# A change to a kernel

A Trainium2 kernel in raw Bass. Each change is traced through the code before it is run; then its result is given, and at the end why.

## The inputs

From the reference program:

~~~python
kernel_name = 'mk_gnn_ffn_d1_gnn_r8_639efb'
_drawn_inputs = setup_inputs
def setup_inputs(seed: int=0):
    np.random.seed(seed)
    _w = jnp.asarray
    def _rec_inputs():
        import jax
        import jax.numpy as jnp
        _gk = jax.random.key(seed)
        x = -0.000202 + 1 * jax.random.normal(jax.random.fold_in(_gk, 1), (6250, 256), jnp.float32)
        src = jax.random.randint(jax.random.fold_in(_gk, 2), (100000,), 0, 6250, jnp.int32)
        dst = jax.random.randint(jax.random.fold_in(_gk, 3), (100000,), 0, 6250, jnp.int32)
        _o = jnp.argsort(dst, stable=True)
        src = src[_o]
        dst = dst[_o]
        return (x, src, dst)
    x, src, dst = _rec_inputs()
    def _L0_gnn_setup():
        import jax, jax.numpy as jnp
        import numpy as np
        N_NODES = 3125
        N_EDGES = 50000
        D = 256
        key = jax.random.key(seed)
        k1, k2, k3, k4, k5 = jax.random.split(key, 5)
        feat = jax.random.normal(k1, (N_NODES, D), dtype=jnp.float32)
        src = jax.random.randint(k2, (N_EDGES,), 0, N_NODES, dtype=jnp.int32)
        dst = jax.random.randint(k3, (N_EDGES,), 0, N_NODES, dtype=jnp.int32)
        a = float(np.sqrt(6.0 / (D + D)))
        W1 = jax.random.uniform(k4, (D, D), minval=-a, maxval=a, dtype=jnp.float32)
        W2 = jax.random.uniform(k5, (D, D), minval=-a, maxval=a, dtype=jnp.float32)
        b = jnp.zeros((D,), dtype=jnp.float32)
        return {'feat': feat, 'W1': W1, 'W2': W2, 'b': b, 'src': src, 'dst': dst}
    _L0_gnn_all = _L0_gnn_setup()
    _L0_gnn_in = {k: v for k, v in _L0_gnn_all.items() if k in ('W1', 'W2', 'b')}
    del _L0_gnn_all
    def _L0_ffn_setup():
        import jax, jax.numpy as jnp
        import numpy as np
        C = 256
        HID = 1024
        E = 8
        TEMP = 1.0
        key = jax.random.key(seed)
        ks = jax.random.split(key, 7)
        x = jax.random.normal(ks[0], (8, 2048, C), dtype=jnp.float32)
        W1 = jax.random.normal(ks[1], (C, HID), dtype=jnp.float32) * 0.02
        b1 = jnp.zeros((HID,), dtype=jnp.float32)
        Wg = jax.random.normal(ks[2], (HID, E), dtype=jnp.float32) * 0.02
        bg = jnp.zeros((E,), dtype=jnp.float32)
        Wd = jax.random.normal(ks[3], (E, HID, C), dtype=jnp.float32) * 0.02
        bd = jnp.zeros((E, C), dtype=jnp.float32)
        return {'x': x, 'W1': W1, 'b1': b1, 'Wg': Wg, 'bg': bg, 'Wd': Wd, 'bd': bd}
    _L0_ffn_all = _L0_ffn_setup()
    _L0_ffn_in = {k: v for k, v in _L0_ffn_all.items() if k in ('W1', 'b1', 'Wg', 'bg', 'Wd', 'bd')}
    del _L0_ffn_all
    return {'x': x, 'src': src, 'dst': dst, 'L0_gnn_W1': _L0_gnn_in['W1'], 'L0_gnn_W2': _L0_gnn_in['W2'], 'L0_gnn_b': _L0_gnn_in['b'], 'L0_ffn_W1': _L0_ffn_in['W1'], 'L0_ffn_b1': _L0_ffn_in['b1'], 'L0_ffn_Wg': _L0_ffn_in['Wg'], 'L0_ffn_bg': _L0_ffn_in['bg'], 'L0_ffn_Wd': _L0_ffn_in['Wd'], 'L0_ffn_bd': _L0_ffn_in['bd']}
def setup_inputs(seed=0):
    import zlib
    import numpy as np
    out = dict(_drawn_inputs(seed))
    spreads = {'L0_gnn_b': (0.0, 0.8),
     'L0_ffn_b1': (0.0, 0.567),
     'L0_ffn_bg': (0.0, 0.394),
     'L0_ffn_bd': (0.0, 0.562)}
    factors = {'L0_gnn_W2': 3.847, 'L0_ffn_Wg': 2.843, 'L0_ffn_Wd': 3.247}
    for name, (base, spread) in spreads.items():
        noise = np.random.default_rng([zlib.crc32(name.encode()), seed]).standard_normal(out[name].shape)
        drawn = base * np.exp(spread * noise) if base else spread * noise
        out[name] = jnp.asarray(drawn.astype(out[name].dtype))
    for name, factor in factors.items():
        out[name] = (out[name] * factor).astype(out[name].dtype)
    return out
~~~

## The kernel

This version passes the check below. Parts that the changes do not touch are left out, as marked.

~~~python
from contextlib import ExitStack
import concourse.bass as bass
from concourse import mybir
F32 = mybir.dt.float32
BF16 = mybir.dt.bfloat16
F16 = mybir.dt.float16
I32 = mybir.dt.int32
ALU = mybir.AluOpType
ACT = mybir.ActivationFunctionType
AX = mybir.AxisListType
P = 128
N = 6250
D = 256
NE = 100000
HID = 1024
EX = 8
KD = D // P
KH = HID // P
NT = (N + P - 1) // P
LASTN = N - (NT - 1) * P
NLO = P
NHI = NT
HC = 4
ET = 4
GE = ET * P
NG = -(-NE // GE)
NET = NG * ET
WIN = 64
PER = 4
NI = NG // PER
LATE = 2
assert NI == NT and NI * PER == NG
# ... lines 33 to 36 left out
BR = NET // NB
# ... lines 38 to 40 left out
HT = NET // HC
# ... lines 42 to 44 left out
WI = EX * KH // WC
# ... lines 46 to 48 left out
GS = 2048.0
GC = 7
class Chain:
    def __init__(self, eng, sem):
        self.eng, self.sem, self.base, self.k = eng, sem, 0, 0
    def __call__(self, ins):
        ins.then_inc(self.sem, 1)
        self.k += 1
        self.eng.wait_ge(self.sem, self.base + self.k)
# ... lines 58 to 61 left out
def build(nc, x, src, dst, gnn_w1, gnn_w2, gnn_b, w1, b1, wg, bg, wd, bd, out):
    ctx = ExitStack()
    with ctx:
        ctx.enter_context(nc.allow_non_contiguous_dma("small transposed bias loads"))
        def sb(name, shape, dt=F32):
            return ctx.enter_context(nc.sbuf_tensor(name, shape, dt))
        def bank(name):
            return ctx.enter_context(nc.psum_tensor(name, [P, 512], F32))
        def sem(name):
            return ctx.enter_context(nc.semaphore(name))
        g_dram = nc.dram_tensor("g_scratch", (NT * P, 2 * D), F16, kind="Internal").ap()
        tok_dram = nc.dram_tensor("tok_scratch", (NT * P, 2 * D), F32, kind="Internal").ap()
        accT = sb("accT", [P, KD, ACCW])
# ... lines 75 to 81 stand in the diff
        hist_i = big[:, SO:SO + NET].bitcast(I32)
# ... lines 83 to 98 stand in the diff
        bg_sb = sb("bg_sb", [P, EX])
        src_idx = sb("src_idx", [P, NET], I32)
        dstf = sb("dstf", [P, NET + ET])
        cnt_row = sb("cnt_row", [1, ACCW], BF16)
        cnt_t = sb("cnt_t", [1, P])
        rel = sb("rel", [P, NET + ET])
        acc0 = accT[:, 0, :]
        acc1 = accT[:, 1, :]
        nat = lambda k: work[0:BR, k * NB * P:(k + 1) * NB * P]
        nat_i = [nat(k).bitcast(I32).rearrange("p (b c) -> p b c", b=NB) for k in (0, 1)]
# ... lines 109 to 115 stand in the diff
        ones = sb("ones", [P, P])
        row0 = sb("row0", [P, P])
        upper = sb("upper", [P, P], BF16)
        ones_h = sb("ones_h", [P, P], BF16)
        iota_i = sb("iota_i", [P, SW], I32)
        iota_f = sb("iota_f", [P, P])
        lo_c = sb("lo_c", [P, HT], BF16)
        hi_c = sb("hi_c", [P, HT], BF16)
# ... lines 124 to 129 left out
        idx = sb("idx", [P, PER, ET], I32)
        ones_f = sb("ones_f", [P, 1], F16)
        woh = sb("woh", [P, 2, ET, WIN], F16)
        ssum = sb("ssum", [P, NT])
        nmean = sb("nmean", [P, NT])
        ssq = sb("ssq", [P, NT])
        rstd = sb("rstd", [P, NT])
        nb = sb("nb", [P, NT])
        deg = sb("deg", [P, NT])
# ... lines 139 to 145 stand in the diff
        fu = sb("fu", [P, 2, D])
        lT = sb("lT", [P, 2 * KD, P])
        emb = sb("emb", [P, D])
# ... lines 149 to 155 stand in the diff
        ss = sb("ss", [P, 1])
        rn = sb("rn", [P, 1])
        nrm = sb("nrm", [P, 1])
        sd = sb("sd", [P, 1])
        eps_t = sb("eps_t", [P, 1])
# ... lines 161 to 168 left out
        scale = sb("scale", [P, 4])
        inv = sb("inv", [P, 2])
        ident_h = sb("ident_h", [P, P], F16)
        bd_sb = acc1[:, 0:EX * D]
        w1h = acc1[:, EX * D:EX * D + KD * HID].bitcast(F16).rearrange("p (a k n) -> p a k n", a=2, k=KD)
        hf = acc1[:, EX * D + KD * HID:EX * D + KD * HID + 2 * KH * P].rearrange("p (b n) -> p b n", b=2)
        bigh = big[:, :].bitcast(F16)
        xTh = xT[:, :, :, :].rearrange("p b k n -> p b (k n)").bitcast(F16)\
            .rearrange("p b (q n) -> p b q n", q=2 * KD)
# ... lines 178 to 214 left out
        bkC = bank("bkC")
# ... lines 216 to 218 left out
        bkL = bank("bkL")
        bkT2 = (bkT, bkL)
        bkY = (bkE, bkC)
        segc = [b[0:1, KD * WIN:(KD + 1) * WIN] for b in bkA]
        segp = [b[:, 0:KD * WIN].rearrange("p (h w) -> p h w", h=KD) for b in bkA]
# ... lines 224 to 233 stand in the diff
        slow_sum = sem("slow_sum"); slow_added = sem("slow_added")
        idx_in = [sem(f"idx_in{s}") for s in range(PER)]
        landed = [sem(f"landed{s}") for s in range(PER)]
        oh_ready = sem("oh_ready"); seg_done = sem("seg_done"); seg_added = sem("seg_added")
        xt_in = sem("xt_in"); fu_ready = sem("fu_ready"); fu_t = sem("fu_t"); l_ready = sem("l_ready")
        e_done = sem("e_done"); e_ready = sem("e_ready"); ss_ready = sem("ss_ready"); nrm_ready = sem("nrm_ready"); var_ready = sem("var_ready"); sd_ready = sem("sd_ready"); roots = sem("roots"); x2_ready = sem("x2_ready")
        xn_ready = sem("xn_ready"); xn_t = sem("xn_t"); xt_ready = sem("xt_ready")
        h_done = [sem("h_done0"), sem("h_done1")]; gelu_done = sem("gelu_done")
        lg_done = sem("lg_done"); lg_read = sem("lg_read"); tok_stored = sem("tok_stored"); wd_in = sem("wd_in"); bd_in = sem("bd_in")
        exp_in = sem("exp_in"); exp_done = sem("exp_done"); oneh_ready = sem("oneh_ready"); ranks = sem("ranks")
        pm_oh = sem("pm_oh"); pm_used = sem("pm_used"); slots_ready = sem("slots_ready")
        gi_in = [sem(f"gi_in{s}") for s in range(UN)]
        si_in = [sem(f"si_in{s}") for s in range(UN)]
        tok_in = [sem(f"tok_in{s}") for s in range(UN)]
        stored = [sem(f"stored{s}") for s in range(UN)]
        t2_done = sem("t2_done"); t2_read = sem("t2_read"); h2_done = sem("h2_done"); gelu2 = sem("gelu2")
        row_ready = sem("row_ready"); norm_hi = sem("norm_hi"); max_ready = sem("max_ready"); max_sum = sem("max_sum")
        scales_set = sem("scales_set"); wd_max = sem("wd_max"); wd_split = sem("wd_split"); w1_hi = sem("w1_hi")
        w1_split = sem("w1_split"); h_hi = sem("h_hi"); h_split = sem("h_split")
        y_done = sem("y_done"); y_read = sem("y_read"); o_ready = sem("o_ready"); slots_used = sem("slots_used")
        ticks = sem("ticks")
        def wait_count(eng, s, value):
            eng.wait_ge(s, value)
# ... lines 257 to 262 stand in the diff
        assert WD1 + WI < NI
        def edge_loop(eng, body, at_wd1=None):
            for i in range(SEG1):
                body(i)
            if at_wd1 is None:
                with eng.Fori(SEG1, NI) as i:
                    body(i)
            else:
                with eng.Fori(SEG1, WD1) as i:
                    body(i)
                at_wd1()
                with eng.Fori(WD1, NI) as i:
                    body(i)
        @block.sync
        def _(sp):
# ... lines 278 to 288 left out
                .then_inc(hist_in, 16)
            for c in range(6):
                sp.dma_start(xs[:, 8 * c:8 * c + 8, :],
                             x[8 * c * P:8 * (c + 1) * P, :].rearrange("(t p) d -> p t d", p=P)).then_inc(x_in, 16)
            sp.dma_start(xs[0:LASTN, NT - 1, :], x[(NT - 1) * P:N, :]).then_inc(x_in, 16)
# ... lines 294 to 300 stand in the diff
                with sp.Fori(0, NG) as n:
                    sp.wait_ge(slow_sum, n * NSW + 1)
                    sp.dma_start(idx[:, 0, :], src_idx[:, bass.ds(n * ET, ET)]).then_inc(slow_idx, 16)
                sp.wait_ge(slow_landed, NG * ET * 16)
# ... lines 305 to 311 stand in the diff
                for s in range(PER):
                    if not last:
                        sp.wait_ge(landed[s], (i + 1) * (ET * 16))
                        sp.dma_start(idx[:, s, :], src_idx[:, bass.ds((i + 1) * (PER * ET) + s * ET, ET)])\
                          .then_inc(idx_in[s], 16)
# ... lines 317 to 328 left out
            with sp.Fori(SEG1, SEG1 + WI) as i:
# ... lines 330 to 332 left out
            with sp.Fori(SEG1 + WI, NI - 1) as i:
# ... lines 334 to 341 left out
            sp.dma_start(bd_sb, bd.rearrange("e n -> (e n)").partition_broadcast(P)).then_inc(bd_in, 16)
# ... lines 343 to 353 left out
            with sp.Fori(1, NJ // UN) as u:
# ... lines 355 to 357 left out
        def _(pool):
            own = Chain(pool, pool_own)
# ... lines 360 to 362 left out
            pool.memset(xs[:, NT - 1, :], 0.0).then_inc(pads_set, 1)
            pool.memset(ones[:, :], 1.0).then_inc(consts, 1)
            own(pool.memset(ident[:, :], 0.0))
# ... lines 366 to 368 left out
            own(pool.memset(row0[:, :], 0.0))
            pool.memset(row0[0:1, :], 1.0).then_inc(consts, 1)
            pool.iota(lim_i[:, :], pattern=[[P, NI], [0, PER]], base=-P * (LATE - 1), channel_multiplier=0)\
# ... lines 372 to 374 left out
            own(pool.memset(upper[:, :], 1.0))
# ... lines 376 to 380 left out
            pool.memset(ones_f[:, :], 1.0).then_inc(consts, 1)
            pool.memset(zeros_h[:, :], 0.0).then_inc(consts, 1)
            wait_count(pool, sums_done, 1)
            pool.tensor_scalar(nmean[:, :], ssum[:, :], -1.0 / D, None, ALU.mult).then_inc(mean_ready, 1)
            pool.memset(cnt_row[:, :], 0.0)
# ... lines 386 to 392 stand in the diff
            general = pool.value_load(flag_i[0:1, 0:1], min_val=0, max_val=1)
            with pool.If(general != 0):
                with pool.Fori(0, NG) as n:
                    wait_count(pool, slow_idx, (n + 1) * 16)
                    wait_count(pool, slow_sum, n * NSW + 1)
                    for j in range(ET):
                        gather(0, j, slow_landed)
                wait_count(pool, slow_sum, NG * NSW + 1)
            def body(i):
                for s in range(PER):
                    wait_count(pool, idx_in[s], (i + 1) * 16)
                    if not (isinstance(i, int) and i == 0):
                        wait_count(pool, seg_done, i * PER + s - (PER - 1))
                    for j in range(ET):
                        gather(s, j, landed[s])
            body(0)
            with pool.Fori(1, NI) as i:
                body(i)
            wait_count(pool, l_ready, NT)
            w1_flat = w1_sb[:, :, :].rearrange("p k n -> p (k n)")
# ... lines 413 to 415 left out
            pool.tensor_scalar(w1_scaled, w1_flat, scale[:, 1:2], None, ALU.mult).then_inc(w1_hi, 1)
# ... lines 417 to 419 left out
            pool.tensor_tensor(w1_parts[:, 1, :], w1_scaled, w1_parts[:, 0, :], ALU.subtract).then_inc(w1_split, 1)
# ... lines 421 to 432 left out
            with pool.Fori(1, NJ // UN) as u:
                for s in range(UN):
                    scatter(u - 1, s)
                    fetch(u, s)
            for s in range(UN):
                scatter(NJ // UN - 1, s)
            for s in range(UN):
# ... lines 440 to 455 stand in the diff
                    act.wait_ge(act_own, q - NJUNK + 1)
                act.activation(junk[q % NJUNK], xs[:, t, :], **how).then_inc(act_own, 1)
            for t in range(NT):
                reduce_row(t, t, func=ACT.Copy, accum_out=ssum[:, t:t + 1])
            act.wait_ge(act_own, NT)
            act.sem_inc(sums_done, 1)
            act.wait_ge(mean_ready, 1)
            for t in range(NT):
# ... lines 464 to 481 stand in the diff
                    act.wait_ge(fu_t, t)
                at = bass.ds(t, 1)
                act.activation(fu[:, 0, :], xin[:, :], ACT.Identity, bias=nb[:, at], scale=rstd[:, at])
                act.activation(fu[:, 1, :], xin[:, :], ACT.Identity, bias=usb[:, at], scale=usc[:, at])\
                    .then_inc(fu_ready, 1)
            def tile_gelu(t, first):
                if not first:
                    act.wait_ge(lg_done, t)
                for c in range(KH):
# ... lines 491 to 493 left out
                    ins = act.activation(hT[:, c, :], bkH[b][:, (c % 4) * P:(c % 4 + 1) * P], ACT.Gelu,
                                         bias=b1_sb[:, c:c + 1])
                ins.then_inc(gelu_done, 1)
            def tile_norms(t):
# ... lines 498 to 502 left out
                act.activation(sd[:, :], mv[:, 1:2], ACT.Sqrt, bias=eps_t[:, :]).then_inc(sd_ready, 1)
                act.wait_ge(xn_t, t + 1)
                act.activation(xT[:, 0, :, :], bkL[:, 0:D].rearrange("p (k n) -> p k n", k=KD), ACT.Copy)\
                    .then_inc(xt_ready, 1)
            act.wait_ge(weights_in, 7 * 16)
# ... lines 508 to 526 left out
            def t_copy(j, s):
                act.wait_ge(t2_done, j + 1)
                act.activation(xTh[:, s % 2, :, :], bkT2[s % 2][:, :].rearrange("p (q n) -> p q n", q=2 * KD), ACT.Copy)\
                    .then_inc(t2_read, 1)
            def gelu_tile(j, s, first):
                for b in (0, 1):
# ... lines 533 to 536 left out
                    for c in range(4 * b, 4 * b + 4):
                        ins = act.activation(hf[:, s % 2, c * P:(c + 1) * P], hb[:, (c % 4) * P:(c % 4 + 1) * P],
                                             ACT.Gelu, bias=b1_sb[:, c:c + 1], scale=inv[:, 0:1])
                    ins.then_inc(gelu2, 1)
# ... lines 541 to 548 left out
            with act.Fori(1, NJ // UN - 1) as u:
# ... lines 550 to 552 left out
        def _(dve):
            own = Chain(dve, dve_own)
# ... lines 555 to 561 left out
            own(dve.tensor_scalar(part_i, hist_i, P - 1, None, ALU.bitwise_and))
            own(dve.tensor_copy(hist_lo, part_i))
            own(dve.tensor_scalar(part_i, hist_i, 7, None, ALU.arith_shift_right))
            own(dve.tensor_copy(hist_hi, part_i))
# ... lines 566 to 569 left out
            def table(banks, k, out_t, least):
                dve.wait_ge(tables_t, k + 1)
                dve.tensor_scalar(out_t[:, 0:H], banks[0][:, 0:H], least, None, ALU.max)
                own(dve.tensor_scalar(out_t[:, H:NET], banks[1][:, 0:NET - H], least, None, ALU.max))
            table((bkT, bkE), 0, src_idx, 0.0)
            table(bkH, 1, dstf, -1.0)
            dve.memset(rel[:, NET:NET + ET], -FAR)
            dve.sem_inc(dst_ready, 1)
            dve.wait_ge(base_bc, 1)
            own(dve.tensor_copy(basef[:, :], bkL[:, 0:NG]))
# ... lines 580 to 592 stand in the diff
                at, d = bass.ds(c * HT, HT), dstf[:, bass.ds(c * HT, HT)]
                rc, v, v2 = rel[:, at], viol[:, at], viol2[:, at]
                chunk_own(dve.tensor_tensor(rc.rearrange("p (n j) -> p n j", j=ET), d.rearrange("p (n j) -> p n j", j=ET),
                                            basef[:, bass.ds(c * (HT // ET), HT // ET)].unsqueeze(2)
                                            .to_broadcast([P, HT // ET, ET]), ALU.subtract))
                chunk_own(dve.tensor_scalar(v, rc, 0.0, None, ALU.is_lt))
# ... lines 599 to 604 stand in the diff
            own(dve.tensor_scalar(deg[:, :], bkC[:, 0:NT], 1.0, None, ALU.max))
            dve.wait_ge(ssq_done, 1)
            own(dve.tensor_scalar(ssq[:, :], ssq[:, :], 1.0 / D, EPS, ALU.mult, ALU.add))
            dve.sem_inc(deg_read, 1)
# ... lines 609 to 631 stand in the diff
            dve.tensor_copy(flag_i[:, :], small[0:1, 3:4])
            own(dve.tensor_scalar(rel[:, 0:NET], rel[:, 0:NET], small[:, 4:5], None, ALU.add))
# ... lines 634 to 640 stand in the diff
                SLOW_OWN = 4
                with dve.Fori(0, NG) as n:
                    with dve.Fori(0, NSW) as w:
                        slow.at((n * NSW + w) * SLOW_OWN)
                        slow(dve.tensor_copy(small[:, 1:2], iota_i[:, bass.ds(w, 1)]))
                        slow(dve.tensor_scalar(small[:, 1:2], small[:, 1:2], -float(SW), None, ALU.mult))
                        slow(dve.tensor_scalar(small[:, 4:8], dstf[:, bass.ds(n * ET, ET)], small[:, 1:2], None,
                                               ALU.add))
                        for j in range(ET):
                            ins = dve.tensor_scalar(slow_oh[:, j, :], slow_iota, small[:, 4 + j:5 + j], None,
                                                    ALU.is_equal)
                        ins.then_inc(slow_oh_ready, 1)
                        dve.wait_ge(slow_sum, n * NSW + w + 2)
                        for h in range(KD):
                            a = accT[:, h, bass.ds(w * SW, SW)]
                            ins = dve.tensor_tensor(a, bkA[h][:, :], a, ALU.add)
                        a = cnt_row[:, bass.ds(w * SW, SW)]
                        slow(dve.tensor_tensor(a, bkC[0:1, :], a, ALU.add))
                        dve.sem_inc(slow_added, 1)
                        assert slow.k == SLOW_OWN
            dve.sem_inc(acc_zero, 1)
            def windows(n, slot2):
                dve.tensor_tensor(woh[:, slot2, :, :], iota_f[:, 0:WIN].unsqueeze(1).to_broadcast([P, ET, WIN]),
                                  rel[:, bass.ds(n * ET, ET)].unsqueeze(2).to_broadcast([P, ET, WIN]),
                                  ALU.is_equal).then_inc(oh_ready, 1)
# ... lines 666 to 674 left out
            def piece0(t, first):
# ... lines 676 to 680 left out
                fT = bkT[:, 0:D].rearrange("p (k n) -> p k n", k=KD)
                uT = bkT[:, D:2 * D].rearrange("p (k n) -> p k n", k=KD)
                dve.tensor_tensor(lT[:, 0:KD, :], uT, g, ALU.add)
                dve.tensor_tensor(lT[:, KD:2 * KD, :], fT, g, ALU.mult).then_inc(l_ready, 1)
                dve.wait_ge(l_ready, t + 1)
            def piece1(t, first):
                dve.wait_ge(e_done, t + 1)
                loop_own(dve.tensor_scalar(reff[:, :], bkE[:, D:D + 1], 0.5, reffs[:, bass.ds(t, 1)], ALU.is_gt, ALU.mult))
                loop_own(dve.scalar_tensor_tensor(emb[:, :], bkE[:, 0:D], reff[:, :], gb_sb[:, :], ALU.mult, ALU.add))
# ... lines 690 to 693 left out
            def piece2(t, first):
# ... lines 695 to 707 left out
                xn, parts = emb2[:, :], xcat[:, D:2 * D].bitcast(F16)
                dve.tensor_scalar(xn, x2, mv[:, 0:1], rstd2[:, :], ALU.subtract, ALU.mult).then_inc(xn_ready, 1)
                dve.wait_ge(xn_ready, t + 1)
                dve.tensor_scalar(parts[:, 0:D], xn, GS, None, ALU.mult).then_inc(norm_hi, 1)
                dve.wait_ge(norm_hi, t + 1)
                dve.scalar_tensor_tensor(parts[:, D:2 * D], xn, GS, parts[:, 0:D], ALU.mult, ALU.subtract)\
                    .then_inc(row_ready, 1)
            def piece3(t, first):
                if not first:
                    dve.wait_ge(lg_done, t)
                    dve.tensor_tensor(logits[:, bass.ds(t - 1, 1), :], bkC[:, 0:EX].unsqueeze(1),
                                      bg_sb[:, :].unsqueeze(1), ALU.add).then_inc(lg_read, 1)
            PIECES = (piece0, piece1, piece2, piece3)
            OWN_EDGE, OWN_TILE = PER, 6
            def body(i):
                tile = not (isinstance(i, int) and i < LATE)
                loop_own.at(i * OWN_EDGE + (i - LATE) * OWN_TILE if tile else i * OWN_EDGE)
                for s in range(PER):
                    n = i * PER + s
# ... lines 727 to 733 left out
            def wd_max_piece(i):
                dve.wait_ge(wd_in, (i - WD0 + 1) * 16)
                dve.tensor_reduce(wmax[:, bass.ds(i - WD0, 1)], big[:, bass.ds((i - WD0) * (WC * D), WC * D)],
                                  AX.X, ALU.max, apply_absolute_value=True).then_inc(wd_max, 1)
            def set_scales():
                dve.wait_ge(wd_max, WI)
                dve.tensor_reduce(wsum[:, 0:1], wmax[:, :], AX.X, ALU.max)
                dve.tensor_reduce(wsum[:, 1:2], w1_sb[:, :, :].rearrange("p k n -> p (k n)"), AX.X, ALU.max,
                                  apply_absolute_value=True)
                dve.tensor_reduce(wsum[:, 2:3], b1_sb[:, :], AX.X, ALU.max, apply_absolute_value=True)\
                    .then_inc(max_ready, 1)
                dve.wait_ge(max_sum, 1)
                own(dve.tensor_scalar(bound[:, 0:3], bkT[:, 0:3], 1e-30, None, ALU.max))
                own(dve.scalar_tensor_tensor(bound[:, 3:4], bound[:, 1:2], float(D), bound[:, 2:3], ALU.mult, ALU.add))
                own(dve.tensor_scalar(pow2[:, :].bitcast(I32), bound[:, :].bitcast(I32), 0x7F800000, None,
                                      ALU.bitwise_and))
                own(dve.reciprocal(scale[:, :], pow2[:, :]))
                own(dve.tensor_scalar(scale[:, :], scale[:, :], 2.0 ** 14, None, ALU.mult))
                dve.tensor_scalar(inv[:, 0:1], pow2[:, 1:2], 2.0 ** -14 / GS, None, ALU.mult)
                own(dve.tensor_scalar(inv[:, 1:2], pow2[:, 0:1], 2.0 ** -28, None, ALU.mult))
                own(dve.tensor_scalar(inv[:, 1:2], inv[:, 1:2], pow2[:, 3:4], None, ALU.mult))
# ... lines 755 to 757 left out
            def wd_split_piece(i):
                q = i - WD1
                piece = big[:, bass.ds(q * (WC * D), WC * D)]
                rows4 = piece.rearrange("p (c n) -> p c n", c=WC)
                wd_own.at(q * WD_OWN)
                wd_own(dve.tensor_scalar(wtmp_h[:, :, 0, :], rows4, scale[:, 0:1], None, ALU.mult))
                wd_own(dve.scalar_tensor_tensor(wtmp_h[:, :, 1, :], rows4, scale[:, 0:1], wtmp_h[:, :, 0, :], ALU.mult,
                                                ALU.subtract))
# ... lines 766 to 770 left out
            with dve.Fori(WD0, WD1) as i:
# ... lines 772 to 774 left out
            with dve.Fori(WD1, WD1 + WI) as i:
                body(i)
                wd_split_piece(i)
            with dve.Fori(WD1 + WI, NI) as i:
# ... lines 779 to 789 left out
            loop_own(dve.tensor_tensor(logits[:, NT - 1, :], bkC[:, 0:EX], bg_sb[:, :], ALU.add))
# ... lines 791 to 796 left out
            dve.tensor_tensor(ra[:, :, :], logits[:, :, :], by_e(mx), ALU.subtract).then_inc(exp_in, 1)
# ... lines 798 to 803 left out
            r(dve.tensor_tensor(oneh[:, :, :], by_e(mx), by_t(rank8), ALU.is_equal))
            r(dve.tensor_scalar(valid[:, :], tid[:, :], float(N), None, ALU.is_le))
# ... lines 806 to 812 left out
            r(dve.tensor_scalar(te[:, :], cum[:, :, NT - 1], float(P - 1), None, ALU.add))
# ... lines 814 to 817 left out
            r(dve.tensor_tensor(tstart[:, :], tinc[:, :], te[:, :], ALU.subtract))
            r(dve.tensor_scalar(tstart[:, :], tstart[:, :], float(P), None, ALU.mult))
            r(dve.tensor_tensor(cum[:, :, :], cum[:, :, :], tot[:, :, :], ALU.subtract))
# ... lines 821 to 832 left out
            for t in range(NT):
                if t >= 2:
                    dve.wait_ge(pm_used, t - 1)
                dve.tensor_scalar(ploh[:, t % 2, :], iota_f[:, :], plo[:, t:t + 1], None, ALU.is_equal)
                dve.tensor_scalar(phoh[:, t % 2, 0, :], iota_f[:, 0:NJ], phi[:, t:t + 1], tid[:, t:t + 1],
                                  ALU.is_equal, ALU.mult)
                dve.tensor_scalar(phoh[:, t % 2, 1, :], iota_f[:, 0:NJ], phi[:, t:t + 1], prob[:, t:t + 1],
                                  ALU.is_equal, ALU.mult).then_inc(pm_oh, 1)
# ... lines 841 to 843 left out
            r(dve.tensor_scalar(jexp[:, :], jexp[:, :], float(EX - 1), None, ALU.min))
            r(dve.tensor_copy(jexp_i[:, :], jexp[:, :]))
            dve.wait_ge(pm_used, NT)
            r(dve.tensor_copy(slot[:, :, :], bkC[:, 0:2 * NJ].rearrange("p (a j) -> p a j", a=2)))
            r(dve.tensor_scalar(gidx[:, :], slot[:, 0, :], -1.0, 0.0, ALU.add, ALU.max))
            r(dve.tensor_scalar(sidf[:, :], slot[:, 0, :], 0.5, float(2 * N), ALU.is_lt, ALU.mult))
# ... lines 850 to 853 left out
            def split(u, s, first):
                j = u * UN + s
                for b in (0, 1):
                    half = slice(b * (KH * P // 2), (b + 1) * (KH * P // 2))
                    hi, lo = hs[:, s % 2, 0, half], hs[:, s % 2, 1, half]
# ... lines 859 to 861 left out
                    dve.tensor_scalar(hi, hf[:, s % 2, half], scale[:, 3:4], None, ALU.mult).then_inc(h_hi, 1)
                    dve.wait_ge(h_hi, 2 * j + b + 1)
                    dve.scalar_tensor_tensor(lo, hf[:, s % 2, half], scale[:, 3:4], hi, ALU.mult, ALU.subtract)\
# ... lines 865 to 887 left out
            with dve.Fori(2, NJ // UN) as u:
# ... lines 889 to 891 left out
        def _(pe):
            mm, tr = pe.matmul, pe.transpose
            pe.wait_ge(consts, 13)
            for k, banks in enumerate(((bkT, bkE), bkH)):
                pe.wait_ge(nat_ready, k + 1)
                for b in range(NB):
                    o = banks[b // 4][:, (b % 4) * BR:(b % 4 + 1) * BR]
                    ins = tr(o, nat_f[k][:, b, :], ident[0:BR, 0:BR])
                ins.then_inc(tables_t, 1)
# ... lines 901 to 912 stand in the diff
            general = pe.value_load(flag_i[0:1, 0:1], min_val=0, max_val=1)
            with pe.If(general != 0):
                pe.sem_inc(slow_sum, 1)
                with pe.Fori(0, NG) as n:
                    wait_count(pe, slow_landed, (n + 1) * (ET * 16))
                    with pe.Fori(0, NSW) as w:
                        pe.wait_ge(slow_oh_ready, n * NSW + w + 1)
                        pe.wait_ge(slow_added, n * NSW + w + 1)
                        for h in range(KD):
                            for j in range(ET):
                                for a in (0, 1):
                                    at = (2 * j + a) * D + h * P
                                    mm(bkA[h][:, :], rows_h[:, 0, at:at + P], slow_oh[:, j, :], start=j + a == 0,
                                       stop=j + a == ET)
                        for j in range(ET):
                            ins = mm(bkC[0:1, :], ones_f[:, :], slow_oh[:, j, :], start=j == 0, stop=j == ET - 1)
                        ins.then_inc(slow_sum, 1)
                pe.wait_ge(slow_added, NG * NSW + 1)
            pe.wait_ge(weights_in, 7 * 16)
            def segment(i, s):
                n = i * PER + s
                pe.wait_ge(landed[s], (i + 1) * (ET * 16))
# ... lines 935 to 937 left out
                for h in range(KD):
                    for j in range(ET):
                        for a in (0, 1):
                            at = (2 * j + a) * D + h * P
                            mm(segp[s % 2][:, h, :], rows_h[:, s, at:at + P], woh[:, s % 2, j, :], start=j + a == 0,
                               stop=j + a == ET)
                for j in range(ET):
                    ins = mm(segc[s % 2], ones_f[:, :], woh[:, s % 2, j, :], start=j == 0, stop=j == ET - 1)
                ins.then_inc(seg_done, 1)
            def gates(t):
# ... lines 948 to 950 left out
                for c in range(KH):
                    ins = mm(bkC[:, 0:EX], hT[:, c, :], wg_sb[:, c, :], start=c == 0, stop=c == KH - 1)
                ins.then_inc(lg_done, 1)
            def transpose_fu(t, first):
# ... lines 955 to 957 left out
                for a in range(2):
                    for k in range(KD):
                        q = a * KD + k
                        ins = tr(bkT[:, q * P:(q + 1) * P], fu[:, a, k * P:(k + 1) * P], ident[:, :])
                ins.then_inc(fu_t, 1)
            def embed(t, first):
# ... lines 964 to 966 left out
                mm(bkE[:, D:D + 1], cnt_t[:, :], ones[0:1, 0:1], start=True, stop=True)
                for q in range(2 * KD):
                    ins = mm(bkE[:, 0:D], lT[:, q, :], gw_sb[:, q, :], start=q == 0, stop=q == 2 * KD - 1)
                ins.then_inc(e_done, 1)
            def transpose_xn(t, first):
# ... lines 972 to 974 left out
                for k in range(KD):
                    ins = tr(bkL[:, k * P:(k + 1) * P], emb2[:, k * P:(k + 1) * P], ident[:, :])
                ins.then_inc(xn_t, 1)
            def hidden_bank(out_bank, b):
                for q in range(4):
                    c = 4 * b + q
                    for k in range(KD):
                        ins = mm(out_bank[:, q * P:(q + 1) * P], w1_sb[:, k, c * P:(c + 1) * P], xT[:, 0, k, :],
                                 start=k == 0, stop=k == KD - 1)
                return ins
# ... lines 985 to 1008 left out
            def sum_maxima():
                pe.wait_ge(max_ready, 1)
                mm(bkT[:, 0:3], ones[:, :], wsum[:, 0:3], start=True, stop=True).then_inc(max_sum, 1)
# ... lines 1012 to 1027 left out
            mm(bkT[:, 0:LE], upper[:, :], flat, start=True, stop=True)
            mm(bkE[:, 0:LE], ones_h[:, :], flat, start=True, stop=True).then_inc(ranks, 1)
            for t in range(NT):
                pe.wait_ge(pm_oh, t + 1)
                mm(bkC[:, 0:2 * NJ], ploh[:, t % 2, :], phoh[:, t % 2, :, :].rearrange("p a j -> p (a j)"),
# ... lines 1033 to 1037 left out
            def transpose_tok(u, s, first):
# ... lines 1039 to 1042 left out
                for q in range(2 * KD):
                    ins = mm(bkT2[s % 2][:, q * P:(q + 1) * P], trow_h[s][:, q * P:(q + 1) * P], ident_h[:, :],
                             start=True, stop=True)
                ins.then_inc(t2_done, 1)
            def hidden2(u, s, first):
# ... lines 1048 to 1051 left out
                for b in (0, 1):
                    for q in range(4):
                        c = 4 * b + q
                        for n, (k, wpart, xpart) in enumerate((k, wp, xp) for k in range(KD) for wp, xp in PRODUCTS):
                            ins = mm((bkH, bkA)[s % 2][b][:, q * P:(q + 1) * P], w1h[:, wpart, k, c * P:(c + 1) * P],
                                     xTh[:, s % 2, xpart * KD + k, :], start=n == 0, stop=n == KD * len(PRODUCTS) - 1)
                    ins.then_inc(h2_done, 1)
            def expert(u, s, first):
# ... lines 1060 to 1064 left out
                for c in range(KH):
                    for n, (hpart, wpart) in enumerate(PRODUCTS):
                        ins = mm(bkY[s % 2][:, 0:D], hs[:, s % 2, hpart, c * P:(c + 1) * P],
                                 bigh[:, bass.ds(e * (2 * KH * D) + (2 * c + wpart) * D, D)],
                                 start=c + n == 0, stop=c == KH - 1 and n == len(PRODUCTS) - 1)
                ins.then_inc(y_done, 1)
# ... lines 1071 to 1083 left out
            with pe.Fori(1, NJ // UN - 1) as u:
# ... lines 1085 to 1087 left out
def kernel(x, src, dst, L0_gnn_W1, L0_gnn_W2, L0_gnn_b, L0_ffn_W1, L0_ffn_b1, L0_ffn_Wg, L0_ffn_bg, L0_ffn_Wd,
# ... lines 1089 to 1093 left out
    inputs = dict(x=x, src=src, dst=dst, gnn_w1=L0_gnn_W1, gnn_w2=L0_gnn_W2, gnn_b=L0_gnn_b, w1=L0_ffn_W1,
                  b1=L0_ffn_b1, wg=L0_ffn_Wg, bg=L0_ffn_bg, wd=L0_ffn_Wd, bd=L0_ffn_bd)
# ... lines 1096 to 1104 left out
~~~

## The check

Each version is built for the chip and then run in the instruction-level simulator with its race detector on. The run must end, and the outputs must be finite and agree with the reference within bounds. A version can fail by a data race, a semaphore race, a deadlock, NaN or inf, wrong values, a read of memory that it has not written, or a refusal by the build. The simulator fills memory that was never written with NaN and refuses most reads of bytes that still belong to an earlier tile. The race detector takes semaphore waits and drains, with what follows from them, as order. Queue order serves between TensorE's matmuls and transposes, except in the row-tile case below; on another engine it does not order a compute instruction's write after an earlier compute instruction's read, whatever the distance. It also counts as data races, when nothing orders them, two engines on one PSUM bank and 32-partition quadrant, reads included; two matmuls from different row tiles of one tiling mode into one bank and quadrant; and two Pool instructions in which different Q7 cores both read or both write the same 16 partitions, the cores being counted from each operand's start partition. A wait on an engine's compute instruction covers its earlier compute instructions. Most reads of SBUF or PSUM bytes last written under another tensor's name are refused, padding included.

## Change 1, to the kernel above

~~~diff
--- before.py
+++ after.py
@@ -75,7 +75,6 @@
         big = sb("big", [P, EX * KH * D])
         wd_sb = big[:, :].rearrange("p (e c n) -> p (e c) n", e=EX, c=KH)
         xs = big[:, 0:NT * D].rearrange("p (t d) -> p t d", d=D)
-        xg = big[:, 0:NT * D].bitcast(F16).rearrange("p (t a d) -> p t a d", t=NT, a=2)
         slow_oh = big[:, 0:ET * SW // 2].bitcast(F16).rearrange("p (j w) -> p j w", j=ET)
         slow_iota = big[:, ET * SW:ET * SW + SW]
         SO = NT * D
@@ -83,16 +82,21 @@
         part_i = big[:, SO + NET:SO + 2 * NET].bitcast(I32)
         hist_lo = big[:, SO + 2 * NET:SO + 2 * NET + NET // 2].bitcast(BF16)
         hist_hi = big[:, SO + 3 * NET:SO + 3 * NET + NET // 2].bitcast(BF16)
-        work = sb("work", [P, PER * ET * D + 2 * KH * P])
+        WORK = PER * ET * D + 2 * KH * P
+        arena = sb("arena", [P, WORK + KD * HID + 2 * KD * D + 2 * KD * P])
+        work = arena[:, 0:WORK]
         rows = work[:, 0:PER * ET * D].rearrange("p (s d) -> p s d", s=PER)
         rows_h = rows.bitcast(F16)
-        gtmp = work[:, 0:3 * GC * D].rearrange("p (r t d) -> p r t d", r=3, t=GC)
+        gout = work[:, 0:3 * GC * D].bitcast(F16).rearrange("p (r t a d) -> p r t a d", r=3, t=GC, a=2)
         hT = work[:, PER * ET * D:PER * ET * D + KH * P].rearrange("p (c n) -> p c n", c=KH)
         wtmp = work[:, PER * ET * D + KH * P:]
         wtmp_h = wtmp.bitcast(F16).rearrange("p (c a n) -> p c a n", c=WC, a=2)
         hs = work[:, PER * ET * D:].bitcast(F16).rearrange("p (b a n) -> p b a n", b=2, a=2)
-        w1_sb = sb("w1_sb", [P, KD, HID])
-        gw_sb = sb("gw_sb", [P, 2 * KD, D])
+        w1_sb = arena[:, WORK:WORK + KD * HID].rearrange("p (k n) -> p k n", k=KD)
+        AT = WORK + KD * HID
+        gw_sb = arena[:, AT:AT + 2 * KD * D].rearrange("p (k n) -> p k n", k=2 * KD)
+        AT += 2 * KD * D
+        xT = arena[:, AT:AT + 2 * KD * P].rearrange("p (b k n) -> p b k n", b=2, k=KD)
         gb_sb = sb("gb_sb", [P, D])
         b1_sb = sb("b1_sb", [P, KH])
         wg_sb = sb("wg_sb", [P, KH, EX])
@@ -109,7 +113,7 @@
         nat_f = [nat(2 + k).rearrange("p (b c) -> p b c", b=NB) for k in (0, 1)]
         bins_lo = accT[:, :, :].rearrange("p h w -> p (h w)")[:, 0:NLO * HT // 2].bitcast(BF16)\
             .rearrange("p (b t) -> p b t", t=HT)
-        bins_hi = work[:, 0:NHI * HT // 2].bitcast(BF16).rearrange("p (b t) -> p b t", t=HT)
+        bins_hi = arena[:, 0:2 * (NHI * HT // 2)].bitcast(BF16).rearrange("p (s b t) -> p s b t", s=2, t=HT)
         viol = big[:, SO:SO + NET]
         viol2 = big[:, SO + NET:SO + 2 * NET]
         ident = sb("ident", [P, P])
@@ -139,7 +143,6 @@
         reffs = sb("reffs", [P, NT])
         rs = sb("rs", [P, NT])
         gsc = sb("gsc", [P, NT])
-        gsb = sb("gsb", [P, NT])
         usc = sb("usc", [P, NT])
         usb = sb("usb", [P, NT])
         xin = sb("xin", [P, D])
@@ -149,7 +152,6 @@
         emb2 = sb("emb2", [P, D])
         sqj = sb("sqj", [P, D])
         xcat = sb("xcat", [P, 2 * D])
-        xT = sb("xT", [P, 2, KD, P])
         junk = [xin[:, :], emb[:, :], emb2[:, :], sqj[:, :]]
         NJUNK = len(junk)
         reff = sb("reff", [P, 1])
@@ -224,10 +226,11 @@
         pads_set = sem("pads_set"); edges_in = sem("edges_in"); x_in = sem("x_in"); weights_in = sem("weights_in")
         consts = sem("consts"); pool_own = sem("pool_own"); dve_own = sem("dve_own")
         nat_ready = sem("nat_ready"); tables_t = sem("tables_t"); tables_read = sem("tables_read")
+        centred = sem("centred")
         sums_done = sem("sums_done"); mean_ready = sem("mean_ready"); ssq_done = sem("ssq_done"); scales = sem("scales")
         hist_oh = sem("hist_oh"); hist_used = sem("hist_used"); hist_in = sem("hist_in")
         deg_read = sem("deg_read"); slow_own = sem("slow_own"); act_own = sem("act_own"); hist_own = sem("hist_own"); edge_own = sem("edge_own")
-        g_f32 = sem("g_f32"); g_hi = sem("g_hi"); g_lo = sem("g_lo"); g_stored = sem("g_stored"); acc_zero = sem("acc_zero")
+        g_hi_dve = sem("g_hi_dve"); g_hi = sem("g_hi"); g_lo = sem("g_lo"); g_stored = [sem(f"g_stored{s}") for s in range(3)]; acc_zero = sem("acc_zero")
         dst_ready = sem("dst_ready"); base_bc = sem("base_bc"); viol_ready = sem("viol_ready"); viol_sum = sem("viol_sum")
         flag_ready = sem("flag_ready")
         slow_idx = sem("slow_idx"); slow_landed = sem("slow_landed"); slow_oh_ready = sem("slow_oh_ready")
@@ -257,6 +260,7 @@
             if not isinstance(value, int):
                 eng.sem_inc(ticks, 1)
         block = ctx.enter_context(nc.Block())
+        STORES = [len(range(q, NT // GC, 3)) for q in range(3)]
         SEG1 = LATE + 2
         WD0 = SEG1 + 1
         WD1 = WD0 + WI
@@ -294,7 +298,7 @@
             for c in range(7):
                 sp.wait_ge(g_lo, c + 1)
                 sp.dma_start(g_dram[GC * c * P:GC * (c + 1) * P, :].rearrange("(t p) d -> p t d", p=P),
-                             xg[:, GC * c:GC * (c + 1), :, :].rearrange("p t a d -> p t (a d)")).then_inc(g_stored, 16)
+                             gout[:, c % 3, :, :, :].rearrange("p t a d -> p t (a d)")).then_inc(g_stored[c % 3], 16)
             sp.wait_ge(flag_ready, 1)
             general = sp.value_load(flag_i[0:1, 0:1], min_val=0, max_val=1)
             with sp.If(general != 0):
@@ -305,7 +309,8 @@
             for s in range(PER):
                 sp.dma_start(idx[:, s, :], src_idx[:, s * ET:(s + 1) * ET]).then_inc(idx_in[s], 16)
             sp.dma_start(xin[:, :], x[0:P, :]).then_inc(xt_in, 16)
-            sp.wait_ge(g_stored, 7 * 16)
+            for q in range(3):
+                sp.wait_ge(g_stored[q], STORES[q] * 16)
             sp.wait_ge(acc_zero, 2)
             wd_chunks = wd.rearrange("e (c p) n -> p (e c) n", p=P)
             def ahead(i, last):
@@ -386,7 +391,8 @@
             wait_count(pool, hist_used, HC + 1)
             pool.memset(accT[:, :, :], 0.0).then_inc(acc_zero, 1)
             wait_count(pool, flag_ready, 1)
-            wait_count(pool, g_stored, 7 * 16)
+            for q in range(3):
+                wait_count(pool, g_stored[q], STORES[q] * 16)
             def gather(s, j, done):
                 pool.indirect_dma_start(rows_h[:, s, j * 2 * D:(j + 1) * 2 * D], None, g_dram[:, :],
                                         bass.IndirectOffsetOnAxis(idx[:, s, j:j + 1], 0)).then_inc(done, 16)
@@ -440,16 +446,6 @@
                 wait_count(pool, stored[s], 16 * (NJ // UN))
         @block.scalar
         def _(act):
-            for dst_t, src_t in (
-                (gw_sb[:, 0:KD, :], gnn_w1.rearrange("(k p) n -> p k n", p=P)),
-                (gw_sb[:, KD:2 * KD, :], gnn_w2.rearrange("(k p) n -> p k n", p=P)),
-                (gb_sb[:, :], gnn_b.partition_broadcast(P)),
-                (w1_sb[:, :, :], w1.rearrange("(k p) n -> p k n", p=P)),
-                (b1_sb[:, :], b1.rearrange("(c p) -> p c", p=P)),
-                (wg_sb[:, :, :], wg.rearrange("(c p) e -> p c e", p=P)),
-                (bg_sb[:, :], bg.partition_broadcast(P)),
-            ):
-                act.dma_start(dst_t, src_t).then_inc(weights_in, 16)
             act.wait_ge(x_in, 7 * 16)
             def reduce_row(q, t, **how):
                 if q >= NJUNK:
@@ -464,18 +460,32 @@
                 reduce_row(NT + t, t, func=ACT.Square, bias=nmean[:, t:t + 1], accum_out=ssq[:, t:t + 1])
             act.wait_ge(act_own, 2 * NT)
             act.sem_inc(ssq_done, 1)
+            for t in range(NT):
+                ins = act.activation(xs[:, t, :], xs[:, t, :], ACT.Identity, bias=nmean[:, t:t + 1])
+            ins.then_inc(centred, 1)
+            act.wait_ge(centred, 1)
             act.wait_ge(deg_read, 1)
             act.activation(deg[:, :], deg[:, :], ACT.Sqrt)
             act.activation(ssq[:, :], ssq[:, :], ACT.Sqrt).then_inc(roots, 1)
             act.wait_ge(scales, 1)
-            for t in range(NT):
-                c = t // GC
-                if t % GC == 0 and c >= 3:
-                    act.wait_ge(g_lo, c - 2)
-                ins = act.activation(gtmp[:, c % 3, t % GC, :], xs[:, t, :], ACT.Identity, bias=gsb[:, t:t + 1],
-                                     scale=gsc[:, t:t + 1])
-                if t % GC == GC - 1:
-                    ins.then_inc(g_f32, 1)
+            for c in range(NT // GC):
+                if c >= 3:
+                    act.wait_ge(g_stored[c % 3], 16 * (c // 3))
+                for q in range(GC - 1):
+                    t = c * GC + q
+                    ins = act.activation(gout[:, c % 3, q, 0, :], xs[:, t, :], ACT.Copy, scale=gsc[:, t:t + 1])
+                ins.then_inc(g_hi, 1)
+            act.wait_ge(hist_used, HC + 1)
+            for dst_t, src_t in (
+                (gw_sb[:, 0:KD, :], gnn_w1.rearrange("(k p) n -> p k n", p=P)),
+                (gw_sb[:, KD:2 * KD, :], gnn_w2.rearrange("(k p) n -> p k n", p=P)),
+                (gb_sb[:, :], gnn_b.partition_broadcast(P)),
+                (w1_sb[:, :, :], w1.rearrange("(k p) n -> p k n", p=P)),
+                (b1_sb[:, :], b1.rearrange("(c p) -> p c", p=P)),
+                (wg_sb[:, :, :], wg.rearrange("(c p) e -> p c e", p=P)),
+                (bg_sb[:, :], bg.partition_broadcast(P)),
+            ):
+                act.dma_start(dst_t, src_t).then_inc(weights_in, 16)
             def tile_head(t, first=False):
                 act.wait_ge(xt_in, (t + 1) * 16)
                 if not first:
@@ -580,13 +590,13 @@
             dve.tensor_copy(base_i[:, :], basef[0:1, :])
             chunk_own = Chain(dve, hist_own)
             HIST_OWN = 6
-            with dve.Fori(0, HC) as c:
+            def hist_chunk(c, half):
                 chunk_own.at(c * HIST_OWN)
-                dve.wait_ge(hist_used, c + 1)
                 chunk_own(dve.tensor_copy(lo_c[:, :], hist_lo[:, bass.ds(c * HT, HT)]))
                 chunk_own(dve.tensor_copy(hi_c[:, :], hist_hi[:, bass.ds(c * HT, HT)]))
                 for q in range(NHI):
-                    dve.tensor_scalar(bins_hi[:, q, :], hi_c[:, :], float(q), None, ALU.is_equal)
+                    dve.tensor_scalar(bins_hi[:, half, q, :], hi_c[:, :], float(q), None, ALU.is_equal)
+                dve.wait_ge(hist_used, c + 1)
                 for q in range(NLO):
                     ins = dve.tensor_scalar(bins_lo[:, q, :], lo_c[:, :], float(q), None, ALU.is_equal)
                 ins.then_inc(hist_oh, 1)
@@ -599,6 +609,9 @@
                 chunk_own(dve.scalar_tensor_tensor(v2, rc, float(WIN), v, ALU.is_ge, ALU.add))
                 chunk_own(dve.scalar_tensor_tensor(v, d, 0.0, v2, ALU.is_ge, ALU.mult))
                 assert chunk_own.k == HIST_OWN
+            with dve.Fori(0, HC // 2) as c:
+                hist_chunk(2 * c, 0)
+                hist_chunk(2 * c + 1, 1)
             dve.tensor_tensor(viol2[:, 0:NG], basef[:, :], limf[:, :], ALU.is_lt)
             own(dve.tensor_reduce(small[:, 0:1], viol, AX.X, ALU.add))
             dve.wait_ge(hist_used, HC + 1)
@@ -609,23 +622,30 @@
             dve.wait_ge(roots, 1)
             dve.reciprocal(rs[:, :], deg[:, :])
             own(dve.reciprocal(rstd[:, :], ssq[:, :]))
-            own(dve.tensor_tensor(nb[:, :], nmean[:, :], rstd[:, :], ALU.mult))
-            own(dve.tensor_scalar(reffs[:, :], rs[:, :], GS, None, ALU.mult))
-            dve.tensor_tensor(gsc[:, :], rstd[:, :], reffs[:, :], ALU.mult)
-            own(dve.tensor_tensor(gsb[:, :], nb[:, :], reffs[:, :], ALU.mult))
+            own(dve.tensor_tensor(gsc[:, :], rs[:, :], rstd[:, :], ALU.mult))
+            own(dve.tensor_scalar(gsc[:, :], gsc[:, :], GS, None, ALU.mult))
             dve.sem_inc(scales, 1)
+            dve.tensor_tensor(nb[:, :], nmean[:, :], rstd[:, :], ALU.mult)
             own(dve.tensor_scalar(deg[:, :], deg[:, :], GS, None, ALU.mult))
             dve.tensor_tensor(usc[:, :], rstd[:, :], deg[:, :], ALU.mult)
             dve.tensor_tensor(usb[:, :], nb[:, :], deg[:, :], ALU.mult)
             dve.tensor_scalar(reffs[:, :], rs[:, :], 1.0 / GS, None, ALU.mult)
             own(dve.tensor_reduce(small[:, 1:2], viol2[:, 0:NG], AX.X, ALU.add))
             dve.tensor_tensor(small[:, 2:3], small[:, 0:1], small[:, 1:2], ALU.add).then_inc(viol_ready, 1)
+            dve.wait_ge(centred, 1)
             for c in range(NT // GC):
-                dve.wait_ge(g_f32, c + 1)
-                dve.tensor_copy(xg[:, GC * c:GC * (c + 1), 0, :], gtmp[:, c % 3, :, :]).then_inc(g_hi, 1)
+                if c >= 3:
+                    dve.wait_ge(g_stored[c % 3], 16 * (c // 3))
+                t = c * GC + GC - 1
+                dve.tensor_scalar(gout[:, c % 3, GC - 1, 0, :], xs[:, t, :], gsc[:, t:t + 1], None, ALU.mult)\
+                    .then_inc(g_hi_dve, 1)
                 dve.wait_ge(g_hi, c + 1)
-                dve.tensor_tensor(xg[:, GC * c:GC * (c + 1), 1, :], gtmp[:, c % 3, :, :],
-                                  xg[:, GC * c:GC * (c + 1), 0, :], ALU.subtract).then_inc(g_lo, 1)
+                dve.wait_ge(g_hi_dve, c + 1)
+                for q in range(GC):
+                    t = c * GC + q
+                    ins = dve.scalar_tensor_tensor(gout[:, c % 3, q, 1, :], xs[:, t, :], gsc[:, t:t + 1],
+                                                   gout[:, c % 3, q, 0, :], ALU.mult, ALU.subtract)
+                ins.then_inc(g_lo, 1)
             dve.wait_ge(viol_sum, 1)
             own(dve.tensor_scalar(small[:, 3:4], bkL[:, 256:257], 1.0, None, ALU.min))
             own(dve.tensor_scalar(small[:, 4:5], small[:, 3:4], -FAR, None, ALU.mult))
@@ -634,7 +654,8 @@
             dve.sem_inc(flag_ready, 1)
             dve.wait_ge(acc_zero, 1)
             general = dve.value_load(flag_i[0:1, 0:1], min_val=0, max_val=1)
-            dve.wait_ge(g_stored, 7 * 16)
+            for q in range(3):
+                dve.wait_ge(g_stored[q], STORES[q] * 16)
             with dve.If(general != 0):
                 dve.tensor_copy(slow_iota, iota_i[:, :]).then_inc(slow_added, 1)
                 slow = Chain(dve, slow_own)
@@ -901,12 +922,13 @@
             pe.wait_ge(dst_ready, 1)
             mm(bkL[:, 0:NG], row0[:, :], dstf[:, 0:NET:ET], start=True, stop=True).then_inc(base_bc, 1)
             mm(bkC[:, 0:NHI], zeros_h[:, :], zeros_h[:, 0:NHI], start=True, stop=True).then_inc(hist_used, 1)
-            with pe.Fori(0, HC) as c:
-                pe.wait_ge(hist_oh, c + 1)
-                for t in range(HT):
-                    ins = mm(bkC[:, 0:NHI], bins_lo[:, :, t], bins_hi[:, :, t], start=False, stop=False,
-                             skip_group_check=True)
-                ins.then_inc(hist_used, 1)
+            with pe.Fori(0, HC // 2) as c:
+                for half in (0, 1):
+                    pe.wait_ge(hist_oh, 2 * c + half + 1)
+                    for t in range(HT):
+                        ins = mm(bkC[:, 0:NHI], bins_lo[:, :, t], bins_hi[:, half, :, t], start=False, stop=False,
+                                 skip_group_check=True)
+                    ins.then_inc(hist_used, 1)
             pe.wait_ge(viol_ready, 1)
             mm(bkL[:, D:D + 1], ones[:, :], small[:, 2:3], start=True, stop=True).then_inc(viol_sum, 1)
             pe.wait_ge(flag_ready, 1)
~~~

### Trace

**Step 1. The hunks in order.**
- Views: `xg` goes. `work`, `w1_sb`, `gw_sb` and `xT` become slices of one tensor `arena`. `gout` (f16, hi and lo, three slots) replaces `gtmp`.
- `bins_hi` gets two halves over `arena`; `gsb` goes.
- Semaphores: `centred` and `g_hi_dve` are new, `g_f32` goes, `g_stored` becomes three. `STORES` counts stores per slot.
- SP: stores read `gout[:, c % 3]`. SP, Pool and DVE wait on all three `g_stored`.
- ACT: weight DMAs move after the g loop, behind `hist_used`. `xs` is centred in place. ACT writes hi rows directly.
- DVE: `hist_chunk` moves its `hist_used` wait down. Scales are reordered. DVE writes one hi row and all lo rows per chunk.
- PE: the histogram loop is unrolled by two, with a half index.

**Step 2. Sizes and views.** WORK = 4*4*256 + 2*8*128 = 6144. `arena` = 6144 + 2048 + 1024 + 512 = 9728 floats, the sum of the four tensors it replaces; with `gsb` gone the total shrinks. `w1_sb` is 6144..8192, `gw_sb` 8192..9216, `xT` 9216..9728. NT = 49, NET = 784, HT = 196. `bins_hi` takes 2*(49*196/2) = 9604 floats, which bitcast to 19208 bf16 = 2*49*196. It fits. `gout` takes 3*7*256 = 5376 floats = 10752 f16 = 3*7*2*256, inside `work`. All aliases lie under one tensor name, so the name rule is not met between them.

**Step 3. Is the histogram double buffer safe?** Half 0 is arena 0..4802 and half 1 is 4802..9604. Chunk c writes half c%2 before `dve.wait_ge(hist_used, c + 1)`. The half was last read by PE for chunk c-2. `hist_used` counts one for the zero matmul and one per chunk, so chunk c-2 finished means value c. Chunk c-1 already waited `(c-1) + 1` = c.
- c=0, c=1: no earlier chunk used the half.
- c=2: chunk 1 waited 2, so chunk 0 is finished.
- c=3: chunk 2 waited 3, so chunk 1 is finished.

`bins_lo` is single, and its writes stay after `hist_used >= c+1`. PE waits `hist_oh >= 2c + half + 1`: 1, 2, 3, 4, then increments to 5 = HC+1. Both sides agree.

**Step 4. Do `lo_c` and `hi_c` get overwritten while read?** The copies of chunk c+1 no longer follow the `hist_used` wait. The last readers are the `bins_lo` instructions of chunk c. After them come four `chunk_own(...)` calls on DVE, each incrementing and waiting. A wait on an engine's compute instruction covers its earlier compute instructions, so the reads are finished. Two copies and four ops give 6 = HIST_OWN, and `at(c * HIST_OWN)` gets 0, 6, 12, 18.

**Step 5. Does the first `bins_hi` write hit the `nat` views?** `nat` lies at the start of `work`. PE reads `nat_f` in the transposes, which increment `tables_t`; `table(...)` waits for 1 and 2 before the loop. The wait moved out of chunk 0 was not needed for these bytes. `nat_f`'s writer is in left-out lines, but `nat_ready` and the transposes come after it.

**Step 6. Do the weight DMAs collide with half 1?** `w1_sb` and `gw_sb` overlap it. The early DMAs are deleted; the new ones follow `act.wait_ge(hist_used, HC + 1)`, so PE's last read and, through `hist_oh`, DVE's writes are past. They do not overlap `gout`, which ends at 5376. PE waits `weights_in` 7*16 before its segments, and ACT before its tiles. DVE's `gb_sb` use follows `e_done`, hence PE's wait. Nothing that the weight DMAs wait for needs weights: the histogram's one-hots come from `hist_lo` and `hist_hi`.

**Step 7. Centring in place.** `act.activation(xs, xs, Identity, bias=nmean)` follows `act_own >= 2*NT`, so the Square reads are complete. `nmean` is under `mean_ready`. The padded rows are zero with mean zero. The last activation increments `centred`; ACT and DVE both wait for it before reading. No visible instruction needs raw `xs` afterwards; `tile_head` uses `xin`, loaded from `x`.

**Step 8. Scales.** `rs` and `rstd` precede a waited instruction. gsc = rs*rstd, waited, then times GS in place, waited, then `sem_inc(scales)`. With centred x this is the former rstd*rs*GS*(x-mean). `nb` is now issued without a wait, but the next `own` on `deg` covers it before `usb` reads it. `reffs` still ends as rs/GS. Could ACT's `tile_head` read `nb`, `usc` or `usb` too early? ACT's c=3 wait on `g_stored[0]` follows a store that follows DVE's `g_lo`, and DVE issued that after those writes, with semaphore waits between.

**Step 9. The g pipeline, by slots.**
- c=0,1,2: no slot wait. Both engines write slots whose `bins_hi` reads ended: DVE waited `hist_used` 5 before `deg`, and ACT follows through `scales`.
- c=0: ACT writes rows 0..5 hi, `g_hi`=1. DVE writes row 6 hi, `g_hi_dve`=1, waits both, writes seven lo rows, `g_lo`=1. SP waits 1 and stores slot 0.
- c=3: both wait `g_stored[0] >= 16`, the full increment of store 0.
- c=6: both wait `g_stored[0] >= 32`; chunk 3's store is complete.

On one semaphore, store c+3 needs `g_lo` of c+3, which needed the earlier store's full 16, so two stores never share it in flight. The final counts are STORES = 3, 2, 2, seven stores in all, and NT // GC = 7 covers 49 tiles. No cycle: SP waits for DVE, DVE for ACT and older stores.

**Step 10. Operand legality.** `scalar_tensor_tensor` reads f32 `xs`, a [P,1] f32 scalar and an f16 row, all in SBUF, as `wd_split_piece` mixes types. The Trainium skill's page on ScalarE activation LUTs lets scale be a [128,1] pointer. `ACT.Copy` with a pointer scale is a form not printed elsewhere; that page names no exclusion for it, though the tables page says Copy gets its own operand handling. This stays a residual doubt, not a fault. Hi values near 5*2048 stay well inside f16.

**Step 11. Who reuses `gout` after the last stores?** ACT does not wait for the stores of c=4, 5, 6. `hT` at 4096..5120 overlaps slot 2 (3584..5376), read by store 5. ACT writes `hT` only after a hidden layer by PE, which needs `emb2` from DVE. DVE waited on all three `g_stored` before any piece. That closes it. Pool's gathers into `rows_h` also follow all three waits. SP's `wd` loads over `xs` do too, and each `g_lo` follows both engines' `xs` reads for that chunk. `xT` at 9216 is written after the histogram.

**Step 12. Weighing.** No fault was found. The riskiest new access is the early `bins_hi` write before its `hist_used` wait; it is closed by the previous chunk's `dve.wait_ge(hist_used, c + 1)`. Next is reuse of `gout` slots, closed by `g_stored[c % 3]`. What remains is builder handling of Copy with a pointer scale, and unseen lines. The forecast is that the version passes.

Verdict before the run: it passes the check (chance of passing: 85 in 100).

### Result

The version passed the check.

## Why change 1 passed

A near version failed with a semaphore race:

~~~text
SemaphoreRace: DVE (I-1977) waits for semaphore $126 g_stored >= 16, which can be met by SP (I-69) (incremented it to 16) and also by SP (I-71) (incremented it to 32): on hardware the wait may pass after either.
~~~

From that version to this one (the hunks that bear on the fault; 4 others are left out):

~~~diff
--- before.py
+++ after.py
@@ -231,5 +231,5 @@
         hist_oh = sem("hist_oh"); hist_used = sem("hist_used"); hist_in = sem("hist_in")
         deg_read = sem("deg_read"); slow_own = sem("slow_own"); act_own = sem("act_own"); hist_own = sem("hist_own"); edge_own = sem("edge_own")
-        g_hi_dve = sem("g_hi_dve"); g_hi = sem("g_hi"); g_lo = sem("g_lo"); g_stored = sem("g_stored"); acc_zero = sem("acc_zero")
+        g_hi_dve = sem("g_hi_dve"); g_hi = sem("g_hi"); g_lo = sem("g_lo"); g_stored = [sem(f"g_stored{s}") for s in range(3)]; acc_zero = sem("acc_zero")
         dst_ready = sem("dst_ready"); base_bc = sem("base_bc"); viol_ready = sem("viol_ready"); viol_sum = sem("viol_sum")
         flag_ready = sem("flag_ready")
@@ -298,5 +299,5 @@
                 sp.wait_ge(g_lo, c + 1)
                 sp.dma_start(g_dram[GC * c * P:GC * (c + 1) * P, :].rearrange("(t p) d -> p t d", p=P),
-                             gout[:, c % 3, :, :, :].rearrange("p t a d -> p t (a d)")).then_inc(g_stored, 16)
+                             gout[:, c % 3, :, :, :].rearrange("p t a d -> p t (a d)")).then_inc(g_stored[c % 3], 16)
             sp.wait_ge(flag_ready, 1)
             general = sp.value_load(flag_i[0:1, 0:1], min_val=0, max_val=1)
@@ -468,5 +471,5 @@
             for c in range(NT // GC):
                 if c >= 3:
-                    act.wait_ge(g_stored, 16 * (c - 2))
+                    act.wait_ge(g_stored[c % 3], 16 * (c // 3))
                 for q in range(GC - 1):
                     t = c * GC + q
@@ -633,5 +636,5 @@
             for c in range(NT // GC):
                 if c >= 3:
-                    dve.wait_ge(g_stored, 16 * (c - 2))
+                    dve.wait_ge(g_stored[c % 3], 16 * (c // 3))
                 t = c * GC + GC - 1
                 dve.tensor_scalar(gout[:, c % 3, GC - 1, 0, :], xs[:, t, :], gsc[:, t:t + 1], None, ALU.mult)\
~~~

The easiest place to break is reuse of `gout`'s three slots. Before writing chunk 3, ACT and DVE must know that store 0 has finished reading slot 0. The line that keeps this right is `dve.wait_ge(g_stored[c % 3], 16 * (c // 3))`, with its ACT twin and `.then_inc(g_stored[c % 3], 16)`. Only stores 0, 3 and 6 count on semaphore 0. Store 3 needs `g_lo` >= 4, which DVE raises after its own 16-wait, so no other increment can meet that wait.

The near version had one `g_stored` and waited for `16 * (c - 2)`, which is 16 at c=3. SP issues each store after `sp.wait_ge(g_lo, c + 1)` and waits for no store to complete. Its message names DVE's `g_stored >= 16`, met by I-69 or I-71, likely stores 0 and 1.

The deciding rule is in the message: the wait may pass after either increment. The Trainium skill's DMA page agrees, asking for one semaphore per in-flight slot. The kernel before the change reused `gtmp` on `g_lo` and waited on `g_stored` only for the total `7 * 16`, which needs all seven stores. Damage on a chip was not run.

The trace in hindsight. The forecast was right. Step 9 decided it: chunk 3 waits 16, chunk 6 waits 32, and "two stores never share it in flight" is the property the near version lacked. Step 12 ranked the early `bins_hi` write above this slot reuse; the near run bears on the slot reuse. Recounted figures hold: 9728, 9604 and 5376 floats, stores 3, 2, 2, and `hist_used` ending at 5. Step 5 left the writer of `nat_f` to left-out lines, and step 11's `hT` argument relies partly on left-out waits. The result settles step 10's doubt, for the build and simulator, about `ACT.Copy` with a pointer `scale`; it settles nothing about the chip.

To carry over. When a change makes DMA stores release ring slots, check each partial-count wait: if another store on the same semaphore is ordered neither after the wait nor after the stores that the wait counts, the count does not say which one landed, so look for one semaphore per slot.
